# Four chained attention layers over a 256-channel map of 4096 positions

A Trainium2 kernel in raw Bass, and a series of changes to it. Each change is traced through the code, then its result is given.

For each layer, `build` runs a projection, an attention and a finish phase on raw engine queues, ordered by counted semaphores. Attention walks `U` units of 512 queries. In each unit the tensor engine issues 32 score chunks on banks 3 to 5, the scalar engine turns them into `m.probs`, and value sums gather in bank 6 or in banks 6 and 7, while vector, Pool and tensor engines share the sum of the probabilities. Between the chunks the tensor engine runs max tiles for the coming units on banks 0 to 2, the vector engine reduces them, and the row maximum is moved through `shift_bank` to become the next shift. The finish phase divides by the denominators, adds the result into `m.x`, and in layer 3 stores `m.x` to `out`.

## The inputs

The reference program's inputs, by name, type and shape:

~~~text
x: float32 [1, 256, 64, 64]
L0_conv_Wf: float32 [256, 256]
L0_conv_Wg: float32 [256, 256]
L0_conv_Wh: float32 [256, 256]
L0_conv_Wv: float32 [256, 256]
L0_conv_Wm: float32 [256, 256]
L1_conv_wq: float32 [32, 256]
L1_conv_bq: float32 [32]
L1_conv_wk: float32 [32, 256]
L1_conv_bk: float32 [32]
L1_conv_wv: float32 [256, 256]
L1_conv_bv: float32 [256]
L1_conv_gamma: float32 [1]
L2_conv_Wq: float32 [256, 256]
L2_conv_bq: float32 [256]
L2_conv_Wk: float32 [256, 256]
L2_conv_bk: float32 [256]
L2_conv_Wv: float32 [256, 256]
L2_conv_bv: float32 [256]
L2_conv_Wo: float32 [256, 256]
L2_conv_bo: float32 [256]
L3_conv_g_w: float32 [128, 256]
L3_conv_g_b: float32 [128]
L3_conv_theta_w: float32 [128, 256]
L3_conv_theta_b: float32 [128]
L3_conv_phi_w: float32 [128, 256]
L3_conv_phi_b: float32 [128]
L3_conv_W_w: float32 [256, 128]
L3_conv_W_b: float32 [256]
~~~

## The kernel

This version passes the check below. Parts that the changes do not touch are left out, as marked.

~~~python
import concourse.bass as bass
from concourse import mybir
from contextlib import ExitStack
F32 = mybir.dt.float32
F32R = mybir.dt.float32r
ALU = mybir.AluOpType
ACT = mybir.ActivationFunctionType
AX = mybir.AxisListType
C, T, P = 256, 4096, 128
CH = C // P
LB = 512
NB = T // LB
NC = T // P
GRID = 16
RING = 8
SPLIT_RING = 4
STACK32 = dict(q_parts=((0, 0, 0), (0, 32, 1), (0, 64, 0)), k_parts=((0, 0, 0), (0, 32, 0), (0, 64, 1)),
               products=((0, 0, 96),), shift=(0, 96), shift_product=0, k_slots=1, q_slots=1)
STACK64 = dict(q_parts=((0, 0, 0), (0, 64, 1), (1, 0, 0)), k_parts=((0, 0, 0), (0, 64, 0), (1, 0, 1)),
               products=((0, 0, 128), (1, 1, 64)), shift=(1, 64), shift_product=1, k_slots=2, q_slots=2)
STACK128 = dict(q_parts=((0, 0, 0), (1, 0, 1)), k_parts=((0, 0, 0), (1, 0, 1)),
                products=((0, 0, 128), (0, 1, 128), (1, 0, 128)), shift=(2, 0), shift_product=None,
                k_slots=2, q_slots=2)
PE_GROUPS = (2, 6)
NOT_PE = tuple(c for c in range(NC) if c // 4 not in PE_GROUPS and c % 4 != 2)
EVEN = tuple(range(0, NC, 2))
NOT_FOURTH = tuple(c for c in range(NC) if c % 4 != 3)
NOT_LATE = tuple(c for c in range(NC) if c not in (23, 27))
LAYERS = (
# ... lines 30 to 37 left out
K_HEADS = {8: K_COLS, 4: K_COLS + C, 1: K_COLS + 2 * C}
def wait_count(eng, sem, value):
    if isinstance(value, int) and value <= 0:
        return
    eng.wait_ge(sem, value)
class Memory:
    def __init__(self, nc, ctx):
        def sb(name, shape, dt=F32):
            return ctx.enter_context(nc.sbuf_tensor(name, shape, dt))
        self.x = sb("x", [P, CH, T])
        self.qk = sb("qk", [P, 27 * 1024], F32R)
        self.v = sb("v", [P, 8192])
        self.probs = sb("probs", [P, RING, LB])
        self.sums = sb("sums", [P, 2, 2, LB])
        self.total = sb("total", [P, LB])
        self.z = sb("z", [P, 2, LB])
        self.folded = sb("folded", [P, LB])
        self.bias = sb("bias", [P, B_COLS])
        self.const = sb("const", [P, K_COLS])
        self.rowmax = sb("rowmax", [P, 4, NB])
        self.negmax = sb("negmax", [P, 4])
        self.shift = sb("shift", [P, 4 * 2 + P - 2], F32R)
        self.ident = sb("ident", [P, P], F32R)
        self.ones2 = sb("ones2", [2, P], F32R)
        self.psum = [ctx.enter_context(nc.psum_tensor(f"bank{i}", [P, 2, LB], F32)) for i in range(4)]
        def dram(name, shape, dt):
            return nc.dram_tensor(name, shape, dt, kind="Internal").ap()
        self.q_dram = dram("q_dram", (2, C, T), F32)
        self.k_dram = dram("k_dram", (2, C, T), F32)
# ... lines 67 to 70 left out
    def bank(self, i):
        return self.psum[i // 2][:, i % 2, :]
def weights_view(m, cols):
    return m.probs[:, :, :].rearrange("p a b -> p (a b)")[:, 0:CH * cols].rearrange("p (k n) -> p k n", k=CH)
def passes(eng, trips, body):
    body(0)
    if trips > 1:
        with eng.Fori(1, trips) as trip:
            body(trip)
def project_phase(nc, sem, m, layer, w, inputs):
# ... lines 81 to 83 left out
    def slots(memory):
        return [memory[:, s * 2 * LB:(s + 1) * 2 * LB].rearrange("p (k n) -> p k n", k=2) for s in range(4)]
# ... lines 86 to 102 left out
    with nc.Block() as block:
        @block.tensor
        def _(pe):
            pe.wait_ge(w_loaded, 16 * CH)
            if layer == 0:
                pe.wait_ge(tables_loaded, 16 * 2)
            def qk_tiles(trip):
                for i in range(body):
                    if layer == 0 and i % (body // 4) == 0:
                        pe.wait_ge(x_loaded[i // (body // 4)], 16)
                    wait_count(pe, lo_done, trip * body + i - 3)
                    for k in range(CH):
                        if layer == 0:
                            lhs, rhs = m.x[:, k, i * P:(i + 1) * P], wt[:, k, 0:LB]
                        else:
                            lhs = wt[:, k, i % groups * rows:(i % groups + 1) * rows]
                            rhs = m.x[:, k, bass.ds(trip * trip_px + i // groups * LB, LB)]
                        mm = nc.tensor.matmul(m.bank(i % 4)[0:rows, :], lhs, rhs, start=k == 0, stop=k == CH - 1)
                    mm.then_inc(qk_done, 1)
            def v_tiles(trip):
                for i in range(v_body):
                    wait_count(pe, v_copied, trip * v_body + i - 3)
                    for k in range(CH):
                        if layer == 0:
                            lhs = wt[:, k, v_col + i % CH * P:v_col + (i % CH + 1) * P]
                            rhs = m.x[:, k, bass.ds(trip * (2 * LB) + i // CH * LB, LB)]
                        else:
                            lhs, rhs = m.x[:, k, i * P:(i + 1) * P], wt[:, k, v_col:v_col + v_n]
                        mm = nc.tensor.matmul(m.bank(4 + i % 4)[:, 0:v_n], lhs, rhs, start=k == 0, stop=k == CH - 1)
                    mm.then_inc(v_done, 1)
            passes(pe, trips, qk_tiles)
            passes(pe, v_trips, v_tiles)
        @block.scalar
        def _(act):
            def round_hi(trip):
                for i in range(body):
                    act.wait_ge(qk_done, trip * body + i + 1)
                    wait_count(act, qk_stored[i % 4], (trip * (body // 4) + i // 4) * (16 * stores))
                    nc.scalar.activation(qks[i % 4][0:rows, 0, :], m.bank(i % 4)[0:rows, :], ACT.Identity,
                                         bias=bias_of(i)).then_inc(hi_done, 1)
            def round_v(trip):
                for i in range(v_body):
                    act.wait_ge(v_done, trip * v_body + i + 1)
                    wait_count(act, v_stored[i % 4], (trip * (v_body // 4) + i // 4) * 16)
                    nc.scalar.activation(vs[i % 4][:, 0, 0:v_n].bitcast(F32R), m.bank(4 + i % 4)[:, 0:v_n],
                                         ACT.Copy).then_inc(v_hi_done, 1)
            passes(act, trips, round_hi)
            if cfg["split_v"]:
                passes(act, v_trips, round_v)
        @block.vector
        def _(dve):
            def round_lo(trip):
                for i in range(body):
                    dve.wait_ge(hi_done, trip * body + i + 1)
                    nc.vector.scalar_tensor_tensor(out=qks[i % 4][0:rows, 1, :], in0=m.bank(i % 4)[0:rows, :],
                                                   scalar=bias_of(i), in1=qks[i % 4][0:rows, 0, :],
                                                   op0=ALU.add, op1=ALU.subtract).then_inc(lo_done, 1)
            def copy_v(trip):
                for i in range(v_body):
                    bank = m.bank(4 + i % 4)[:, 0:v_n]
                    if cfg["split_v"]:
                        dve.wait_ge(v_hi_done, trip * v_body + i + 1)
                        nc.vector.tensor_tensor(vs[i % 4][:, 1, 0:v_n].bitcast(F32R), bank, vs[i % 4][:, 0, 0:v_n],
                                                ALU.subtract).then_inc(v_copied, 1)
                        continue
                    dve.wait_ge(v_done, trip * v_body + i + 1)
                    wait_count(dve, v_stored[i % 4], (trip * (v_body // 4) + i // 4) * 16)
                    nc.vector.tensor_copy(vs[i % 4][:, 0, 0:v_n], bank).then_inc(v_copied, 1)
            passes(dve, trips, round_lo)
            passes(dve, v_trips, copy_v)
        @block.sync
        def _(sp):
            for k in range(CH):
                sp.dma_start(wt[:, k, :], w[k * P:(k + 1) * P, :]).then_inc(w_loaded, 16)
            if layer == 0:
                x, bias, const = inputs
                sp.dma_start(m.bias[:, :], bias).then_inc(tables_loaded, 16)
                sp.dma_start(m.const[:, :], const[:, 0:K_COLS]).then_inc(tables_loaded, 16)
                for t in range(4):
                    piece = slice(t * (T // 4), (t + 1) * (T // 4))
# ... lines 183 to 217 left out
def invert(nc, dve, packed, parts, inverted):
# ... lines 219 to 222 left out
    nc.vector.tensor_tensor(parts[:, 1, :], packed, parts[:, 0, :].bitcast(F32), ALU.subtract).then_inc(inverted, 1)
def recips_in_dram(m, H, first, end):
    flat = m.recip_dram[0:2 * H * T].rearrange("(k n) -> k n", k=2)
    return flat[:, first:end].rearrange("k (p n) -> p k n", p=P)
def attention_phase(nc, sem, m, layer):
# ... lines 228 to 230 left out
    U = H * NB
# ... lines 232 to 234 left out
    col_tiles = P // width
    shift_slot, shift_row = cfg["shift"]
    b_slots = max(qs, shift_slot + 1)
    stores = 16 * (accs + 1)
    n_q, n_k = len(cfg["q_parts"]), len(cfg["k_parts"])
    split = cfg["split_v"]
    v_parts = 2 if split else 1
    add_shift = cfg["shift_product"] is None
    pool_chunks = cfg["pool_chunks"]
    pe_groups = cfg["pe_groups"]
    vec_chunks = tuple(c for c in range(NC) if c not in pool_chunks and c // 4 not in pe_groups)
    n_pool, n_vec = len(pool_chunks) - 1, max(len(vec_chunks) - 1, 0)
    group = col_tiles
    groups = NC // group
    FOLD_TILE, ADD_AT, PE_SUM_AT, RECIP_AT = 19, 7, 4, 28
    AHEAD, TILE_STEPS = 2, 28
    FOLD_AT = (FOLD_TILE - AHEAD) * TILE_STEPS // (NT - AHEAD)
    fold_rows = 2 * width if col_tiles > 1 else 1
    VALUES_AT, BEHIND = {1: 0, 2: 1, 4: 1}[group], 2 if split else 1
    copy_at = {1: 1, 2: 2, 4: 2}[group]
    fold_bank, shift_bank = m.bank(FOLD_TILE % 3), m.bank(2)
    SHIFT_AT = NC - 2
    tiles_at = [[k for k in range(AHEAD, NT) if (k - AHEAD) * TILE_STEPS // (NT - AHEAD) == c] for c in range(NC)]
    vec_at = [[j for j in range(n_vec) if min(vec_chunks[j + 1] + 2, NC - 1) == c] for c in range(NC)]
    at = 0
    def take(n):
        nonlocal at
        at += n
        return m.qk[:, at - n:at]
    k_still = take(ks * T).rearrange("p (s n) -> p s n", s=ks)
    k_move = take(2 * ks * T) if H > 1 else None
    q_still = take(qs * LB).rearrange("p (s n) -> p s n", s=qs)
    q_move = take(2 * b_slots * LB)
    if split:
        v_head, v_lo = [take(NC * dv).rearrange("p (c d) -> p c d", c=NC) for _ in range(2)]
        probs_hi, probs_lo = [take(SPLIT_RING * LB).rearrange("p (r n) -> p r n", r=SPLIT_RING) for _ in range(2)]
    else:
        v_head = m.v[:, 0:NC * dv].rearrange("p (c d) -> p c d", c=NC)
    rounded = m.shift[:, 0:8].rearrange("p (t k) -> p t k", t=4)
    def shift_spread(u):
        return m.v[:, bass.ds(u % 2 * LB, LB)]
    n_recip = (U - 1) * LB // P
    recip_packed = m.v[:, 4096:4096 + n_recip]
    recip_parts = (k_move[:, 0:2 * n_recip] if H > 1 else take(2 * n_recip)).rearrange("p (k n) -> p k n", k=2)
    def score_bank(c):
        return m.bank(3 + c % 3)
    def sum_step(chunks, engine, j):
        early, whole = m.sums[:, engine, 0, :], m.sums[:, engine, 1, :]
        n_early = len([c for c in chunks[1:] if c < FOLD_AT])
        before = m.probs[:, chunks[0] % RING, :] if j == 0 else early if j <= n_early else whole
        return early if j < n_early else whole, before, m.probs[:, chunks[j + 1] % RING, :]
# ... lines 286 to 291 left out
    def max_bank(k):
        return m.bank((k if k < FOLD_TILE else k + 1) % 3)
    pe_sum_copy = m.z[:, 1, :]
    pe_sum = m.bank(7)
    acc = [m.bank(6), m.bank(7)][0:accs]
    s = {n: sem(f"{n}{layer}") for n in (
        "ones_ready", "zeros_ready", "ident_ready", "max_ready", "max_taken", "max_chained", "shift_ready", "shift_moved", "shift_copied",
        "shift_spread", "spread_copied", "shifted",
        "scores_ready", "probs_ready", "lo_ready", "values_done", "values_copied", "pe_summed", "sum_copied", "pool_summed", "vec_summed",
        "pe_sum_added", "totals", "den_ready", "den_copied", "z_stored", "k_moving_in", "q_moving_in")}
    den_in, inverted, recip_stored = sem(f"den_in{layer}"), sem(f"inverted{layer}"), sem(f"recip_stored{layer}")
    q_still_in = [sem(f"q_still_in{layer}_{t}") for t in range(4)]
    k_still_in = [sem(f"k_still_in{layer}_{t}") for t in range(4)]
    v_in = [sem(f"v_in{layer}_{t}") for t in range(4)]
    def units(eng, unit):
        unit(0, True, 2)
        with eng.Fori(1, U - 2) as u:
            unit(u, False, 2)
        unit(U - 2, False, 1)
        unit(U - 1, False, 0)
    with nc.Block() as block:
        @block.tensor
        def _(pe):
            def max_tile(b, k):
                t, part = k // per_row, k % per_row
                if k == 0:
                    if H > 1:
                        pe.wait_ge(s["k_moving_in"], (b // NB + 1) * (16 * n_k))
                    elif isinstance(b, int) and b == 0:
                        for piece in range(4):
                            pe.wait_ge(k_still_in[piece], 16 * n_k)
                if part == 0:
                    pe.wait_ge(q_still_in[t], (b + 1) * (16 * n_q))
                if k == FOLD_TILE + 2:
                    wait_count(pe, s["den_copied"], b - 1)
                else:
                    if k == 2 and add_shift:
                        wait_count(pe, s["spread_copied"], b)
                    wait_count(pe, s["max_taken"], b * NT + k - (1 if k in (FOLD_TILE, FOLD_TILE + 1) else 2))
                for i, (sk, sq, rows) in enumerate(products):
                    mm = nc.tensor.matmul(max_bank(k), q_still[0:rows, sq, t * P:(t + 1) * P],
                                          moving_k(b, sk, rows, part * LB), start=i == 0, stop=i == len(products) - 1)
                mm.then_inc(s["max_ready"], 1)
            def shift_rows(b):
                pe.wait_ge(s["shift_ready"], b + 1)
                for t in range(4):
                    mm = nc.tensor.matmul(shift_bank[:, t * P:(t + 1) * P], m.shift[:, 2 * t:2 * t + P], m.ident[:, :],
                                          start=True, stop=True)
                mm.then_inc(s["shift_moved"], 1)
            def spread_shift(b):
                pe.wait_ge(s["shift_copied"], b + 1)
                nc.tensor.matmul(shift_bank, m.ones2[:, :], moving_q(b, shift_slot, 0, 2),
                                 start=True, stop=True).then_inc(s["shift_spread"], 1)
            def scores(u, c):
                if c == 0:
                    if not add_shift:
                        pe.wait_ge(s["shift_copied"], u + 1)
                    pe.wait_ge(s["q_moving_in"], (u + 1) * (16 * n_q))
                if c % 8 == 0:
                    pe.wait_ge(k_still_in[c // 8], (u // NB + 1) * (16 * n_k))
                wait_count(pe, s["probs_ready"], u * NC + (c - 1 if c < 2 else 0 if c == 2 else c - 2))
                out = score_bank(c)
                for i, (sk, sq, rows) in enumerate(products):
                    rows += 2 * (i == cfg["shift_product"])
                    mm = nc.tensor.matmul(out, k_still[0:rows, sk, c * P:(c + 1) * P], moving_q(u, sq, 0, rows),
                                          start=i == 0, stop=i == len(products) - 1)
                mm.then_inc(s["scores_ready"], 1)
            def values(u, g):
                pe.wait_ge(s["probs_ready"], u * NC + group * (g + 1))
# ... lines 361 to 364 left out
                if split:
                    for last, (v, p) in enumerate(((v_head, probs_hi), (v_lo, probs_hi), (v_head, probs_lo))):
                        if last == 2:
                            pe.wait_ge(s["lo_ready"], u * NC + g + 1)
                        for a in range(accs):
                            mm = nc.tensor.matmul(acc[a], v[:, g, a * P:(a + 1) * P], p[:, g % SPLIT_RING, :],
                                                  start=g == 0 and last == 0, stop=g == NC - 1 and last == 2)
                    mm.then_inc(s["values_done"], 1)
                    return
                for c in range(group * g, group * (g + 1)):
                    r = c % group * width
                    for a in range(accs):
                        mm = nc.tensor.matmul(acc[a][r:r + width, :], v_head[:, c, a * P:a * P + width],
                                              m.probs[:, c % RING, :], start=c < group, stop=c >= NC - group)
                mm.then_inc(s["values_done"], 1)
            def sum_probs(u, g):
                if g == pe_groups[0]:
                    wait_count(pe, s["sum_copied"], u)
                for c in range(group * g, group * (g + 1)):
                    r = c % group * width
                    mm = nc.tensor.matmul(pe_sum[r:r + width, :], m.const[:, K_SUM32:K_SUM32 + width],
                                          m.probs[:, c % RING, :], start=g == pe_groups[0], stop=g == pe_groups[-1])
                mm.then_inc(s["pe_summed"], 1)
            def denominators(u):
                pe.wait_ge(s["totals"], u + 1)
                pe.wait_ge(s["values_copied"], u + 1)
                if not (isinstance(u, int) and u >= U - 2):
                    pe.wait_ge(s["max_taken"], (u + 2) * NT + FOLD_TILE - 2)
                n_ones = width if col_tiles > 1 else 1
                mm = nc.tensor.matmul(fold_bank[0:n_ones, :], m.const[:, K_ONES:K_ONES + n_ones], m.total[:, :],
                                      start=True, stop=True)
                if col_tiles > 1:
                    k = K_SUM32 if width == 32 else K_SUM64
                    mm = nc.tensor.matmul(fold_bank[width:2 * width, :], m.const[:, k:k + width], m.z[:, 0, :],
                                          start=True, stop=True)
                mm.then_inc(s["den_ready"], 1)
            def unit(u, first, follow):
                last = follow == 0
                for c in range(NC):
                    scores(u, c)
                    if not last:
                        for k in tiles_at[c]:
                            if k == FOLD_TILE and not first:
                                denominators(u - 1)
                            max_tile(u + 1, k)
                    elif c == FOLD_AT:
                        denominators(u - 1)
                    if c == SHIFT_AT and not last:
                        shift_rows(u + 1)
                    if c == NC - 1 and add_shift and not last:
                        spread_shift(u + 1)
                    if c == NC - 1 and follow == 2:
                        for k in range(AHEAD):
                            max_tile(u + 2, k)
                    g = c // group
                    if c % group == VALUES_AT:
                        if g >= BEHIND:
                            values(u, g - BEHIND)
                        elif not first:
                            values(u - 1, groups + g - BEHIND)
                    if pe_groups and c % group == group - 1:
                        if g > 0 and g - 1 in pe_groups:
                            sum_probs(u, g - 1)
                        if g == 0 and groups - 1 in pe_groups and not first:
                            sum_probs(u - 1, groups - 1)
            pe.wait_ge(s["ones_ready"], 1)
            pe.wait_ge(s["zeros_ready"], 1)
            pe.wait_ge(s["ident_ready"], 1)
            for k in range(NT):
                max_tile(0, k)
            shift_rows(0)
            if add_shift:
                spread_shift(0)
            for k in range(AHEAD):
                max_tile(1, k)
            units(pe, unit)
            for g in range(groups - BEHIND, groups):
                values(U - 1, g)
            if groups - 1 in pe_groups:
                sum_probs(U - 1, groups - 1)
            denominators(U - 1)
        @block.scalar
        def _(act):
            def copy_shift(u):
                act.wait_ge(s["shift_moved"], u + 1)
                nc.scalar.activation(moving_q(u, shift_slot, shift_row, shift_row + 2), shift_bank[0:2, :],
                                     ACT.Copy).then_inc(s["shift_copied"], 1)
            def copy_spread(b):
                act.wait_ge(s["shift_spread"], b + 1)
                wait_count(act, s["shifted"], (b - 1) * NC)
                nc.scalar.activation(shift_spread(b), shift_bank, ACT.Copy).then_inc(s["spread_copied"], 1)
            def free_probs(u, c):
                if c % group == 0:
                    wait_count(act, s["values_done"], u * groups + (c - (SPLIT_RING if split else RING)) // group + 1)
                before = c - RING
                uu = u if before >= 0 else u - 1
                before %= NC
                if before in pool_chunks:
                    wait_count(act, s["pool_summed"], uu * n_pool + max(pool_chunks.index(before), 1))
                elif before // 4 in pe_groups:
                    wait_count(act, s["pe_summed"], uu * len(pe_groups) + pe_groups.index(before // 4) + 1)
                else:
                    wait_count(act, s["vec_summed"], uu * n_vec + max(vec_chunks.index(before), 1))
            def copy_values(u):
# ... lines 469 to 471 left out
                for a in range(accs):
                    op = nc.scalar.activation(m.z[:, a, :], acc[a], ACT.Copy)
                op.then_inc(s["values_copied"], 1)
            def copy_sum(u):
                act.wait_ge(s["pe_summed"], (u + 1) * len(pe_groups))
                wait_count(act, s["pe_sum_added"], u)
                nc.scalar.activation(pe_sum_copy, pe_sum, ACT.Copy).then_inc(s["sum_copied"], 1)
            def copy_denominators(u):
                act.wait_ge(s["den_ready"], u + 1)
                wait_count(act, s["z_stored"], u * stores)
                nc.scalar.activation(m.folded[0:fold_rows, :], fold_bank[0:fold_rows, :],
                                     ACT.Copy).then_inc(s["den_copied"], 1)
            def unit(u, first, follow):
                last = follow == 0
                for c in range(NC):
                    act.wait_ge(s["shifted"] if add_shift else s["scores_ready"], u * NC + c + 1)
                    free_probs(u, c)
                    if split:
                        nc.scalar.activation(probs_hi[:, c % SPLIT_RING, :], score_bank(c), ACT.Exp, scale=cfg["scale"])
                    nc.scalar.activation(m.probs[:, c % RING, :], score_bank(c), ACT.Exp,
                                         scale=cfg["scale"]).then_inc(s["probs_ready"], 1)
                    if c == copy_at and not first:
                        copy_values(u - 1)
                    if c == PE_SUM_AT and pe_groups and not first:
                        copy_sum(u - 1)
                    if c == FOLD_AT and not first:
                        copy_denominators(u - 1)
                    if c == SHIFT_AT and not last:
                        copy_shift(u + 1)
                    if c == NC - 1 and add_shift and not last:
                        copy_spread(u + 1)
            nc.scalar.activation(m.ident[:, :], m.const[:, K_IDENT:K_IDENT + P], ACT.Copy).then_inc(s["ident_ready"], 1)
            copy_shift(0)
            if add_shift:
                copy_spread(0)
            units(act, unit)
            copy_values(U - 1)
            if pe_groups:
# ... lines 510 to 512 left out
        def _(dve):
            def take_max(b, k):
                dve.wait_ge(s["max_ready"], b * NT + k + 1)
                if k == 0:
                    wait_count(dve, s["shift_ready"], b)
                nc.vector.reduce_max(m.rowmax[:, k // per_row, k % per_row:k % per_row + 1], max_bank(k),
                                     AX.X).then_inc(s["max_taken"], 1)
            def make_shift(b):
                dve.wait_ge(s["max_taken"], (b + 1) * NT)
                nc.vector.reduce_max(m.negmax[:, :], m.rowmax[:, :, :], AX.X).then_inc(s["max_chained"], 1)
                dve.wait_ge(s["max_chained"], b * 2 + 1)
                wait_count(dve, s["shift_moved"], b)
                nc.vector.tensor_scalar(rounded[:, :, 0], m.negmax[:, :], -1.0, None,
                                        ALU.mult).then_inc(s["max_chained"], 1)
                dve.wait_ge(s["max_chained"], b * 2 + 2)
                nc.vector.scalar_tensor_tensor(out=rounded[:, :, 1], in0=m.negmax[:, :], scalar=-1.0,
                                               in1=rounded[:, :, 0].bitcast(F32), op0=ALU.mult,
                                               op1=ALU.subtract).then_inc(s["shift_ready"], 1)
            def add(u, j):
                out, before, tile_in = sum_step(vec_chunks, 1, j)
                dve.wait_ge(s["probs_ready"], u * NC + vec_chunks[j + 1] + 1)
                wait_count(dve, s["vec_summed"], u * n_vec + j)
                wait_count(dve, s["totals"], u if vec_chunks[j + 1] >= FOLD_AT else 0)
                nc.vector.tensor_tensor(out, before, tile_in, ALU.add).then_inc(s["vec_summed"], 1)
# ... lines 537 to 541 left out
            def add_pe_sum(u):
                dve.wait_ge(s["sum_copied"], u + 1)
                dve.wait_ge(s["vec_summed"], (u + 1) * n_vec)
                whole = m.sums[:, 1, 1, :]
                nc.vector.tensor_tensor(whole, whole, pe_sum_copy, ALU.add).then_inc(s["pe_sum_added"], 1)
            def split_probs(u, c):
                dve.wait_ge(s["probs_ready"], u * NC + c + 1)
                wait_count(dve, s["values_done"], u * NC + c - SPLIT_RING + 1)
                nc.vector.tensor_tensor(probs_lo[:, c % SPLIT_RING, :], m.probs[:, c % RING, :],
                                        probs_hi[:, c % SPLIT_RING, :], ALU.subtract).then_inc(s["lo_ready"], 1)
            def unit(u, first, follow):
                last = follow == 0
                for c in range(NC):
                    if add_shift:
                        shift_scores(u, c)
                    if not last:
                        for k in tiles_at[c]:
                            take_max(u + 1, k)
                            if k == NT - 1:
                                make_shift(u + 1)
                    if c == NC - 1 and follow == 2:
                        for k in range(AHEAD):
                            take_max(u + 2, k)
                    if split and c > 0:
                        split_probs(u, c - 1)
                    elif split and not first:
                        split_probs(u - 1, NC - 1)
                    for j in vec_at[c]:
                        add(u, j)
                    if c == PE_SUM_AT + 1 and pe_groups and not first:
                        add_pe_sum(u - 1)
                    if c == RECIP_AT and last:
                        dve.wait_ge(den_in, 16)
                        invert(nc, dve, recip_packed, recip_parts, inverted)
            for k in range(NT):
                take_max(0, k)
            make_shift(0)
            for k in range(AHEAD):
                take_max(1, k)
            units(dve, unit)
            if split:
                split_probs(U - 1, NC - 1)
            if pe_groups:
                add_pe_sum(U - 1)
        @block.gpsimd
        def _(pool):
            nc.gpsimd.memset(m.shift[:, 8:].bitcast(F32), 0.0).then_inc(s["zeros_ready"], 1)
            pool.wait_ge(s["zeros_ready"], 1)
            if cfg["shift_product"] is None:
                nc.gpsimd.memset(m.ones2[:, :].bitcast(F32), 1.0).then_inc(s["ones_ready"], 1)
            else:
                nc.gpsimd.memset(k_still[shift_row:shift_row + 2, shift_slot, :].bitcast(F32), 1.0).then_inc(s["ones_ready"], 1)
            def add(u, j):
                out, before, tile_in = sum_step(pool_chunks, 0, j)
                pool.wait_ge(s["probs_ready"], u * NC + pool_chunks[j + 1] + 1)
                wait_count(pool, s["pool_summed"], u * n_pool + j)
                if pool_chunks[j + 1] >= FOLD_AT:
                    wait_count(pool, s["totals"], u)
                nc.gpsimd.tensor_tensor(out, before, tile_in, ALU.add).then_inc(s["pool_summed"], 1)
            def add_engines(u):
                pool.wait_ge(s["pool_summed"], (u + 1) * n_pool)
                if pe_groups:
                    pool.wait_ge(s["pe_sum_added"], u + 1)
                else:
                    pool.wait_ge(s["vec_summed"], (u + 1) * n_vec)
                wait_count(pool, s["den_ready"], u)
                nc.gpsimd.tensor_tensor(m.total[:, :], m.sums[:, 0, 1, :], m.sums[:, 1, 1, :],
                                        ALU.add).then_inc(s["totals"], 1)
            def unit(u, first, follow):
                last = follow == 0
                for j in range(n_pool):
                    if not first and pool_chunks[j] <= ADD_AT < pool_chunks[j + 1]:
                        add_engines(u - 1)
                    add(u, j)
            units(pool, unit)
            add_engines(U - 1)
        @block.sync
        def _(sp):
# ... lines 620 to 622 left out
            def load_q_still(b, t):
                wait_count(sp, s["max_ready"], (b - 1) * NT + (t + 1) * per_row)
                for slot, r, part in cfg["q_parts"]:
                    load_q(q_still[r:r + dq, slot, t * P:(t + 1) * P], part, b, t * P, P, q_still_in[t])
# ... lines 627 to 630 left out
            def load_k_moving(h):
                wait_count(sp, s["max_ready"], (h - 1) * (NB * NT) + 1)
                for slot, r, part in cfg["k_parts"]:
                    sp.dma_start(k_move[r:r + dq, bass.ds(h % 2 * (ks * T) + slot * T, T)].bitcast(F32),
# ... lines 635 to 643 left out
            def store_z(u):
# ... lines 645 to 649 left out
                sp.dma_start(m.den_dram[bass.ds(u * LB, LB)].rearrange("(o n) -> o n", o=1),
                             m.folded[0:1, :]).then_inc(s["z_stored"], 16)
            def unit(u, moving, still, next_head, first=False):
                if moving:
                    load_q_moving(u + 1)
                for t in range(4):
                    if t == 2 and not first:
                        store_z(u - 1)
                    if still:
                        load_q_still(u + 2, t)
                    if next_head is not None:
                        load_piece(next_head, t)
# ... lines 662 to 692 left out
def finish_phase(nc, sem, m, layer, w, const, out):
    H = LAYERS[layer]["heads"]
# ... lines 695 to 717 left out
    def x_of(n):
        if layer == 0:
            return [m.x[:, k, :].rearrange("p (c j) -> p j c", j=GRID)[:, bass.ds(n * 2, 2), :] for k in range(CH)]
        return [m.x[:, k, bass.ds(n * LB, LB)] for k in range(CH)]
    def blocks(eng, ahead, behind):
        def pair(p, last):
            ahead(p * 2 + 1, p, 1)
            behind(p * 2, 0)
# ... lines 726 to 733 left out
    with nc.Block() as block:
        @block.sync
        def _(sp):
            rows_dram = m.recip_dram[0:2 * H * T].rearrange("(h n) -> h n", h=2 * H)
            sp.dma_start(packed, m.den_dram[H * T - LB:H * T].rearrange("(p n) -> p n", p=P)).then_inc(den_in, 16)
            sp.dma_start(recip_rows[:, 0:T - LB].bitcast(F32), rows_dram[:, 0:T - LB]).then_inc(recip_in, 16)
            sp.dma_start(heads_loaded, const[0:2 * H, K_HEADS[H]:K_HEADS[H] + rh * P]).then_inc(heads_in, 16)
            if w is not None:
                for k in range(kh):
                    sp.dma_start(w_view[:, k, :], w[k * P:(k + 1) * P, :]).then_inc(w_in, 16)
            sp.wait_ge(inverted, 3)
            sp.dma_start(recips_in_dram(m, H, H * T - LB, H * T), packed_parts.bitcast(F32)).then_inc(recip_stored, 16)
            sp.wait_ge(recip_stored, 16)
            sp.dma_start(recip_rows[:, T - LB:T].bitcast(F32), rows_dram[:, T - LB:T]).then_inc(last_recip_in, 16)
            if layer == 3:
                for n in range(NB):
                    sp.wait_ge(x_done, n + 1)
                    sp.dma_start(out.rearrange("(k p) n -> p k n", p=P)[:, :, n * LB:(n + 1) * LB],
                                 m.x[:, :, n * LB:(n + 1) * LB]).then_inc(stored, 16)
                sp.wait_ge(stored, 16 * NB)
        @block.gpsimd
        def _(pool):
            def pair(p):
                for i in range(2):
                    n = p * 2 + i
                    wait_count(pool, y_ready, n - 1)
                    for k in range(zh):
                        pool.dma_start(z_in[i][:, k, :], m.z_dram[k * P:(k + 1) * P, bass.ds(n * LB, LB)]).then_inc(z_loaded[i], 16)
            passes(pool, NB // 2, pair)
        @block.tensor
        def _(pe):
            def spread_recip(n, p, i):
                if isinstance(n, int) and n == NB - 1:
                    pe.wait_ge(last_recip_in, 16)
                wait_count(pe, divided, n - 1)
                for k in range(rh):
                    mm = nc.tensor.matmul(m.psum[2 * i][:, k, :], heads_of[:, k * P:(k + 1) * P],
                                          recip_rows[:, bass.ds(n * LB, LB)], start=True, stop=True)
                mm.then_inc(spread, 1)
            def conv(n, i):
                if layer == 1:
                    return
                pe.wait_ge(y_ready, n + 1)
                wait_count(pe, x_done, n - 1)
                for o in range(CH):
                    for k in range(zh):
                        mm = nc.tensor.matmul(m.psum[2 * i + 1][:, o, :], conv_w[:, k, o * P:(o + 1) * P],
                                              y[i][:, k, :], start=k == 0, stop=k == zh - 1)
                mm.then_inc(conv_done, 1)
            if w is not None:
                pe.wait_ge(w_in, 16 * kh)
            if layer == 0:
                for k in range(CH):
                    for c in range(CH):
                        mm = nc.tensor.matmul(m.psum[3][:, k, 0:C], w_view[:, c, k * P:(k + 1) * P],
                                              w_view[:, c, C:2 * C], start=c == 0, stop=c == CH - 1)
                mm.then_inc(merged, 1)
            pe.wait_ge(heads_copied, 1)
            pe.wait_ge(recip_in, 16)
            if layer == 0:
                pe.wait_ge(merge_copied, 1)
            blocks(pe, spread_recip, conv)
        @block.scalar
        def _(act):
            act.wait_ge(heads_in, 16)
            nc.scalar.activation(heads_of, heads_loaded, ACT.Copy).then_inc(heads_copied, 1)
            if layer == 0:
                act.wait_ge(merged, 1)
                nc.scalar.activation(conv_w, m.psum[3][:, :, 0:C], ACT.Copy).then_inc(merge_copied, 1)
                return
            def add_bias(p):
                for i in range(2):
                    n = p * 2 + i
                    act.wait_ge(divided, n + 1)
                    wait_count(act, x_done if layer == 1 else conv_done, n - 1)
                    col = {1: B_L1_V, 2: B_L2_V, 3: B_L3_V}[layer]
                    for k in range(zh):
                        op = nc.scalar.activation(y[i][:, k, :], z_in[i][:, k, :], ACT.Identity,
                                                  bias=m.bias[:, col + k:col + k + 1])
                    op.then_inc(y_ready, 1)
            passes(act, NB // 2, add_bias)
        @block.vector
        def _(dve):
            def divide(n, p, i):
                dve.wait_ge(spread, n + 1)
                dve.wait_ge(z_loaded[i], (p + 1) * (16 * zh))
                if layer == 0:
                    wait_count(dve, conv_done, n - 1)
                to = z_in[i] if layer else y[i]
                for k in range(zh):
                    op = nc.vector.tensor_tensor(to[:, k, :], z_in[i][:, k, :], m.psum[2 * i][:, k % rh, :], ALU.mult)
                op.then_inc(divided, 1)
            def add_x(n, i):
                dve.wait_ge(conv_done if layer != 1 else y_ready, n + 1)
                for k, xk in enumerate(x_of(n)):
                    if layer == 0:
                        op = nc.vector.tensor_tensor(xk, m.psum[2 * i + 1][:, k, :].rearrange("p (j c) -> p j c", j=2),
                                                     xk, ALU.add)
                    elif layer == 1:
                        op = nc.vector.scalar_tensor_tensor(out=xk, in0=y[i][:, k, :], scalar=m.bias[:, B_GAMMA:B_GAMMA + 1],
                                                            in1=xk, op0=ALU.mult, op1=ALU.add)
                    else:
                        col = {2: B_L2_O, 3: B_L3_O}[layer] + k
                        op = nc.vector.scalar_tensor_tensor(out=xk, in0=m.psum[2 * i + 1][:, k, :],
                                                            scalar=m.bias[:, col:col + 1], in1=xk,
                                                            op0=ALU.add, op1=ALU.add)
                op.then_inc(x_done, 1)
            dve.wait_ge(den_in, 16)
            invert(nc, dve, packed, packed_parts, inverted)
            blocks(dve, divide, add_x)
def build(nc, x, bias, const, proj0, proj1, proj2, proj3, fin0, fin2, fin3, out):
    with ExitStack() as ctx:
        m = Memory(nc, ctx)
        held = []
        def sem(name):
            held.append(nc.alloc_semaphore(name=name))
            return held[-1]
        for layer, (proj, fin) in enumerate(((proj0, fin0), (proj1, None), (proj2, fin2), (proj3, fin3))):
            project_phase(nc, sem, m, layer, proj, (x, bias, const))
            attention_phase(nc, sem, m, layer)
            finish_phase(nc, sem, m, layer, fin, const, out)
            nc.clear_and_free_semaphores(held)
            nc.all_engine_barrier()
            held.clear()
# ... lines 858 to 868 left out
def _const_table(np):
    eye = np.eye(P, dtype=np.float32)
    sum32 = np.tile(np.eye(32, dtype=np.float32), (4, 1))
    sum64 = np.tile(np.eye(64, dtype=np.float32), (2, 1))
    heads = [np.zeros((P, C), np.float32) for _ in K_HEADS]
    for table, H in zip(heads, K_HEADS):
        table[0:2 * H] = np.tile(np.repeat(np.eye(H, dtype=np.float32), C // H, axis=1), (2, 1))
    return np.concatenate([eye, np.ones((P, P), np.float32), sum32, sum64] + heads, axis=1)
def kernel(**inputs):
# ... lines 878 to 896 left out
    args = {n: nc.dram_tensor(f"in_{n}", a.shape, F32, kind="ExternalInput").ap() for n, a in arrays.items()}
    out = nc.dram_tensor("out_x", (C, T), F32, kind="ExternalOutput").ap()
# ... lines 899 to 902 left out
~~~

## The check

Each version is built for the chip and then run in the instruction-level simulator with its race detector on. The run must end, and the outputs must be finite and agree with the reference within bounds. A version can fail by a data race (a PSUM bank conflict among them), a semaphore race, a deadlock, NaN or inf, wrong values, a read of memory that it has not written, or a refusal by the build. The simulator fills memory that was never written with NaN and refuses most reads of bytes that still belong to an earlier tile.

## Change 1, to the kernel above

~~~diff
--- before.py
+++ after.py
@@ -428,8 +428,6 @@
                         if g == 0 and groups - 1 in pe_groups and not first:
                             sum_probs(u - 1, groups - 1)
             pe.wait_ge(s["ones_ready"], 1)
-            pe.wait_ge(s["zeros_ready"], 1)
-            pe.wait_ge(s["ident_ready"], 1)
             for k in range(NT):
                 max_tile(0, k)
             shift_rows(0)
~~~

The change removes the tensor engine's opening waits on `zeros_ready` and `ident_ready`, leaving the wait on `ones_ready`. Two things are to be checked: whether some remaining wait orders the scalar engine's write of `m.ident` before `shift_rows(0)` reads it, and whether the wait on `ones_ready` orders the memset of `m.shift[:, 8:]` before that same read.

The scalar engine fills `m.ident` from `m.const` before `copy_shift(0)` and raises `ident_ready`. `shift_rows(0)` reads `m.ident[:, :]` as its moving operand behind one wait, `pe.wait_ge(s["shift_ready"], b + 1)`. That count comes from `make_shift(0)` on the vector engine, which waits on `max_taken` and `max_chained`, both its own; they are fed by `max_ready` from the tensor engine. In block 0, `max_tile` asks `den_copied` for -1 and, where `add_shift` is set, `spread_copied` for 0, and `wait_count` skips both. The 32 max tiles thus pass between two engines without any count from the scalar engine. Nothing orders the write of `m.ident` before the read: a data race.

For the zeros, Pool issues the memset of `m.shift[:, 8:]`, then holds at `pool.wait_ge(s["zeros_ready"], 1)` until it has completed, and only then issues the memset that raises `ones_ready`. A tensor engine that has seen `ones_ready` at 1 is behind both memsets. This place holds, and the race on `m.ident` remains.

Verdict: it fails with a data race.

Result: the version failed with a data race.

~~~text
RaceCondition: Single-core race (core 0)
READ(ident) without proper synchronization with prior op WRITE(ident) which is Activation instruction #33, but this READ is only synchronized with Activation instructions through #32.
Prior Instruction I-1639 : ACT Activation out=[dt.float32r@ident_set:[[128, 128], [1, 128]]] in=[dt.float32@const_set:[[352, 128], [1, 128]], 0, 1, 0] func=ActivationFunctionType.Copy  update:S[ident_ready0]++1
Current Instruction I-656 :  PE Matmult wait:S[shift_ready0]>=1 out=[dt.float32@bank1_set:[[1024, 128], [1, 128]]] in=[dt.float32r@ident_set:[[128, 128], [1, 128]], dt.float32r@shift_set:[[134, 128], [1, 128]]] start_tensor_calc=True stop_tensor_calc=True tile_size=(128, 128) tile_position=(0, 0) 
~~~

## Change 2, to the kernel above

~~~diff
--- before.py
+++ after.py
@@ -56,8 +56,7 @@
         self.const = sb("const", [P, K_COLS])
         self.rowmax = sb("rowmax", [P, 4, NB])
         self.negmax = sb("negmax", [P, 4])
-        self.shift = sb("shift", [P, 4 * 2 + P - 2], F32R)
-        self.ident = sb("ident", [P, P], F32R)
+        self.shift = sb("shift", [P, 4, 2])
         self.ones2 = sb("ones2", [2, P], F32R)
         self.psum = [ctx.enter_context(nc.psum_tensor(f"bank{i}", [P, 2, LB], F32)) for i in range(4)]
         def dram(name, shape, dt):
@@ -246,8 +245,8 @@
     n_pool, n_vec = len(pool_chunks) - 1, max(len(vec_chunks) - 1, 0)
     group = col_tiles
     groups = NC // group
-    FOLD_TILE, ADD_AT, PE_SUM_AT, RECIP_AT = 19, 7, 4, 28
-    AHEAD, TILE_STEPS = 2, 28
+    FOLD_TILE, ADD_AT, PE_SUM_AT, RECIP_AT = 16, 7, 4, 28
+    AHEAD, TILE_STEPS = 2, 29
     FOLD_AT = (FOLD_TILE - AHEAD) * TILE_STEPS // (NT - AHEAD)
     fold_rows = 2 * width if col_tiles > 1 else 1
     VALUES_AT, BEHIND = {1: 0, 2: 1, 4: 1}[group], 2 if split else 1
@@ -270,7 +269,7 @@
         probs_hi, probs_lo = [take(SPLIT_RING * LB).rearrange("p (r n) -> p r n", r=SPLIT_RING) for _ in range(2)]
     else:
         v_head = m.v[:, 0:NC * dv].rearrange("p (c d) -> p c d", c=NC)
-    rounded = m.shift[:, 0:8].rearrange("p (t k) -> p t k", t=4)
+    rounded = m.shift[:, :, :].bitcast(F32R)
     def shift_spread(u):
         return m.v[:, bass.ds(u % 2 * LB, LB)]
     n_recip = (U - 1) * LB // P
@@ -295,7 +294,7 @@
     pe_sum = m.bank(7)
     acc = [m.bank(6), m.bank(7)][0:accs]
     s = {n: sem(f"{n}{layer}") for n in (
-        "ones_ready", "zeros_ready", "ident_ready", "max_ready", "max_taken", "max_chained", "shift_ready", "shift_moved", "shift_copied",
+        "ones_ready", "max_ready", "max_taken", "max_chained", "shift_ready", "shift_moved", "shift_copied",
         "shift_spread", "spread_copied", "shifted",
         "scores_ready", "probs_ready", "lo_ready", "values_done", "values_copied", "pe_summed", "sum_copied", "pool_summed", "vec_summed",
         "pe_sum_added", "totals", "den_ready", "den_copied", "z_stored", "k_moving_in", "q_moving_in")}
@@ -335,8 +334,8 @@
             def shift_rows(b):
                 pe.wait_ge(s["shift_ready"], b + 1)
                 for t in range(4):
-                    mm = nc.tensor.matmul(shift_bank[:, t * P:(t + 1) * P], m.shift[:, 2 * t:2 * t + P], m.ident[:, :],
-                                          start=True, stop=True)
+                    mm = nc.tensor.matmul(shift_bank[0:2, t * P:(t + 1) * P], m.shift[:, t, :],
+                                          m.const[:, K_IDENT:K_IDENT + P], start=True, stop=True)
                 mm.then_inc(s["shift_moved"], 1)
             def spread_shift(b):
                 pe.wait_ge(s["shift_copied"], b + 1)
@@ -428,8 +427,6 @@
                         if g == 0 and groups - 1 in pe_groups and not first:
                             sum_probs(u - 1, groups - 1)
             pe.wait_ge(s["ones_ready"], 1)
-            pe.wait_ge(s["zeros_ready"], 1)
-            pe.wait_ge(s["ident_ready"], 1)
             for k in range(NT):
                 max_tile(0, k)
             shift_rows(0)
@@ -500,7 +497,6 @@
                         copy_shift(u + 1)
                     if c == NC - 1 and add_shift and not last:
                         copy_spread(u + 1)
-            nc.scalar.activation(m.ident[:, :], m.const[:, K_IDENT:K_IDENT + P], ACT.Copy).then_inc(s["ident_ready"], 1)
             copy_shift(0)
             if add_shift:
                 copy_spread(0)
@@ -526,7 +522,7 @@
                                         ALU.mult).then_inc(s["max_chained"], 1)
                 dve.wait_ge(s["max_chained"], b * 2 + 2)
                 nc.vector.scalar_tensor_tensor(out=rounded[:, :, 1], in0=m.negmax[:, :], scalar=-1.0,
-                                               in1=rounded[:, :, 0].bitcast(F32), op0=ALU.mult,
+                                               in1=m.shift[:, :, 0], op0=ALU.mult,
                                                op1=ALU.subtract).then_inc(s["shift_ready"], 1)
             def add(u, j):
                 out, before, tile_in = sum_step(vec_chunks, 1, j)
@@ -585,8 +581,6 @@
                 add_pe_sum(U - 1)
         @block.gpsimd
         def _(pool):
-            nc.gpsimd.memset(m.shift[:, 8:].bitcast(F32), 0.0).then_inc(s["zeros_ready"], 1)
-            pool.wait_ge(s["zeros_ready"], 1)
             if cfg["shift_product"] is None:
                 nc.gpsimd.memset(m.ones2[:, :].bitcast(F32), 1.0).then_inc(s["ones_ready"], 1)
             else:
~~~

The change makes `m.shift` a `[P, 4, 2]` tensor, multiplies it by the identity in `m.const` into `shift_bank[0:2]`, drops `m.ident` and two semaphores, and moves `FOLD_TILE` and `TILE_STEPS`. Two things are to be checked: whether `shift_rows` produces every row that `copy_shift` reads, and whether the waits around `fold_bank` and `max_bank` hold at the new `FOLD_TILE` and `FOLD_AT`.

`make_shift` puts the negated, rounded maximum and its remainder in the two columns of `m.shift[:, t, :]`. Each matmul of `shift_rows` multiplies that 128 by 2 slice by the identity, so it writes rows 0 and 1 of 128 columns; four fill `shift_bank[0:2, :]`, all that `copy_shift` reads. The fourth raises `shift_moved`, on which both `copy_shift` and the next write of `m.shift` wait. The tensor engine waited for `m.const` through `tables_loaded`.

Tile 14 uses bank 2, tile 15 bank 0, the fold bank 1, then tiles 16, 17 and 18 banks 2, 0 and 1. Tiles 16 and 17 wait for `k - 1`, which covers tiles 14 and 15. `denominators(u - 1)` waits for `max_taken` at (u + 1) * 32 + 14, so tile 13 has left bank 1. Tile 18 waits for `den_copied` at u, that fold's copy; unit 0 has no fold, and tile 16's wait covers tile 13. `FOLD_AT` is 14 * 29 // 30 = 13, tile 16's own step, and `sum_step` and the waits on `totals` in both `add` functions split the chunks by that same value. Tile 31 falls in step 28, before `SHIFT_AT` = 30.

Verdict: it passes the check.

Result: the version passed the check.

## Change 3, on top of change 2

~~~diff
--- before.py
+++ after.py
@@ -400,7 +400,8 @@
             def unit(u, first, follow):
                 last = follow == 0
                 for c in range(NC):
-                    scores(u, c)
+                    if c > 0:
+                        scores(u, c)
                     if not last:
                         for k in tiles_at[c]:
                             if k == FOLD_TILE and not first:
@@ -408,6 +409,8 @@
                             max_tile(u + 1, k)
                     elif c == FOLD_AT:
                         denominators(u - 1)
+                    if c == 0:
+                        scores(u, c)
                     if c == SHIFT_AT and not last:
                         shift_rows(u + 1)
                     if c == NC - 1 and add_shift and not last:
@@ -842,7 +845,7 @@
         def sem(name):
             held.append(nc.alloc_semaphore(name=name))
             return held[-1]
-        for layer, (proj, fin) in enumerate(((proj0, fin0), (proj1, None), (proj2, fin2), (proj3, fin3))):
+        for layer, (proj, fin) in enumerate(((proj0, fin0), (proj1, None), (proj2, fin2), (proj3, fin3))[:1]):
             project_phase(nc, sem, m, layer, proj, (x, bias, const))
             attention_phase(nc, sem, m, layer)
             finish_phase(nc, sem, m, layer, fin, const, out)
~~~

The change issues `scores(u, 0)` after the max tiles of step 0 instead of before them, and slices the layer loop in `build` with `[:1]`. Two things are to be checked: whether the layers still run include the one whose `finish_phase` stores to `out`, and whether the max tiles in `tiles_at[0]` wait on no `max_taken` count that the vector engine reaches only after `scores(u, 0)`.

The store to `out` stands under `if layer == 3:`, and `[:1]` leaves only layer 0, so `out` stays unwritten. That fault shows only when outputs are compared, after the run.

`tiles_at[0]` holds tiles 2 and 3. For block u + 1 they wait on `max_taken` at (u + 1) * 32 and (u + 1) * 32 + 1, met by tile 31 of block u and tile 0 of block u + 1, both taken before the vector engine enters unit u. No circle forms.

`max_bank(2)` and `shift_bank` are both bank 2. Under `STACK32`, `add_shift` is false, and the tensor engine's one wait for the copy out of that bank is `pe.wait_ge(s["shift_copied"], u + 1)` inside `scores(u, 0)`. It now comes after tile 2. In unit 0, tile 2 needs `max_taken` at 32, already reached before `shift_rows(0)`, so it writes bank 2 while `copy_shift(0)` reads rows 0 and 1. The Trainium skill, "PSUM — Partial Sum Buffer", calls two engines on one bank and quadrant a collision. This race is met first.

Verdict: it fails with a data race.

Result: the version failed with a data race.

~~~text
PsumBankConflict: PSUM bank conflict (core 0): Activation READ(bank1) and the earlier PE WRITE(bank1) both use PSUM bank 2, partitions 0-31, and nothing orders them: the earlier instruction is PE instruction #135 and engine Activation is only synchronized with PE instructions through #132. Two engines may not access one 2048-byte PSUM bank within the same 32-partition quadrant at the same time, reads included and whether or not their bytes overlap (here partitions 0-127 on PE and 0-1 on Activation): the bank is one single-ported RAM per partition and the hardware does not arbitrate. On trn2 the NEFF runs to completion and NRT reports TRAINIUM_NC_ERROR_TYPE_PSUM_COLLISION (NRT_EXEC_COMPLETED_WITH_ERR, code 1004), a colliding read can return corrupted data and a colliding Activation or DVE write is mostly dropped; measured for every pairing of a PE write, an Activation read or write and a DVE read or write in one block, clean across quadrants and across banks. Order the two with a semaphore wait, or put them on different banks. (neuron-cc's scheduler fences such pairs, in a pass concourse does not run; Tile serializes the accesses to each PSUM bank.)
[cut]
~~~

## Change 4, on top of change 2

~~~diff
--- before.py
+++ after.py
@@ -245,8 +245,8 @@
     n_pool, n_vec = len(pool_chunks) - 1, max(len(vec_chunks) - 1, 0)
     group = col_tiles
     groups = NC // group
-    FOLD_TILE, ADD_AT, PE_SUM_AT, RECIP_AT = 16, 7, 4, 28
-    AHEAD, TILE_STEPS = 2, 29
+    FOLD_TILE, ADD_AT, PE_SUM_AT, RECIP_AT = 19, 7, 4, 28
+    AHEAD, TILE_STEPS = 2, 28
     FOLD_AT = (FOLD_TILE - AHEAD) * TILE_STEPS // (NT - AHEAD)
     fold_rows = 2 * width if col_tiles > 1 else 1
     VALUES_AT, BEHIND = {1: 0, 2: 1, 4: 1}[group], 2 if split else 1
@@ -408,6 +408,8 @@
                             max_tile(u + 1, k)
                     elif c == FOLD_AT:
                         denominators(u - 1)
+                    if c == 0:
+                        scores(u, c)
                     if c == SHIFT_AT and not last:
                         shift_rows(u + 1)
                     if c == NC - 1 and add_shift and not last:
~~~

The change restores `FOLD_TILE` to 19 and `TILE_STEPS` to 28, and adds a call of `scores(u, c)` at `c == 0` after the max tiles, beside the existing call. Two things are to be checked: whether `scores_ready` rises by exactly `NC` per unit as its waiters count, and whether each write of `score_bank(0)` is ordered against the reads of that bank.

`scores` ends in `mm.then_inc(s["scores_ready"], 1)`. Step 0 now calls it twice, so a unit raises the count 33 times for `NC` = 32 steps, while the scalar engine under `STACK32` waits for `u * NC + c + 1`. In unit 0, step 0 asks for 1, which the first call gives. Step 1 asks for 2, which the second call of chunk 0 gives, so the Exp of chunk 1 is let through too early. That is a fault, but step 0 comes before it.

Both calls write `score_bank(0)`, bank 3. The Exp of step 0 reads that bank as soon as `scores_ready` is 1. The second call's guard is `probs_ready` at `u * NC + c - 1`, which is -1 in unit 0, and `wait_count` skips it. Its waits on `shift_copied`, `q_moving_in` and `k_still_in[0]` were met by the first call, and tiles 2 and 3 in between wait only on vector engine counts. The second write and the Exp read of bank 3 are unordered: a bank conflict.

Verdict: it fails with a data race.

Result: the version failed with a data race.

~~~text
PsumBankConflict: PSUM bank conflict (core 0): Activation READ(bank1) and the earlier PE WRITE(bank1) both use PSUM bank 3, partitions 0-31, and nothing orders them: the earlier instruction is PE instruction #138 and engine Activation is only synchronized with PE instructions through #135. Two engines may not access one 2048-byte PSUM bank within the same 32-partition quadrant at the same time, reads included and whether or not their bytes overlap (here partitions 0-127 on PE and 0-127 on Activation): the bank is one single-ported RAM per partition and the hardware does not arbitrate. On trn2 the NEFF runs to completion and NRT reports TRAINIUM_NC_ERROR_TYPE_PSUM_COLLISION (NRT_EXEC_COMPLETED_WITH_ERR, code 1004), a colliding read can return corrupted data and a colliding Activation or DVE write is mostly dropped; measured for every pairing of a PE write, an Activation read or write and a DVE read or write in one block, clean across quadrants and across banks. Order the two with a semaphore wait, or put them on different banks. (neuron-cc's scheduler fences such pairs, in a pass concourse does not run; Tile serializes the accesses to each PSUM bank.)
[cut]
~~~

## Change 5, on top of change 2

~~~diff
--- before.py
+++ after.py
@@ -245,8 +245,8 @@
     n_pool, n_vec = len(pool_chunks) - 1, max(len(vec_chunks) - 1, 0)
     group = col_tiles
     groups = NC // group
-    FOLD_TILE, ADD_AT, PE_SUM_AT, RECIP_AT = 16, 7, 4, 28
-    AHEAD, TILE_STEPS = 2, 29
+    FOLD_TILE, ADD_AT, PE_SUM_AT, RECIP_AT = 19, 7, 4, 28
+    AHEAD, TILE_STEPS = 2, 28
     FOLD_AT = (FOLD_TILE - AHEAD) * TILE_STEPS // (NT - AHEAD)
     fold_rows = 2 * width if col_tiles > 1 else 1
     VALUES_AT, BEHIND = {1: 0, 2: 1, 4: 1}[group], 2 if split else 1
@@ -303,11 +303,10 @@
     k_still_in = [sem(f"k_still_in{layer}_{t}") for t in range(4)]
     v_in = [sem(f"v_in{layer}_{t}") for t in range(4)]
     def units(eng, unit):
-        unit(0, True, 2)
-        with eng.Fori(1, U - 2) as u:
-            unit(u, False, 2)
-        unit(U - 2, False, 1)
-        unit(U - 1, False, 0)
+        unit(0, True, False)
+        with eng.Fori(1, U - 1) as u:
+            unit(u, False, False)
+        unit(U - 1, False, True)
     with nc.Block() as block:
         @block.tensor
         def _(pe):
@@ -397,10 +396,10 @@
                     mm = nc.tensor.matmul(fold_bank[width:2 * width, :], m.const[:, k:k + width], m.z[:, 0, :],
                                           start=True, stop=True)
                 mm.then_inc(s["den_ready"], 1)
-            def unit(u, first, follow):
-                last = follow == 0
+            def unit(u, first, last):
                 for c in range(NC):
-                    scores(u, c)
+                    if c > 0:
+                        scores(u, c)
                     if not last:
                         for k in tiles_at[c]:
                             if k == FOLD_TILE and not first:
@@ -408,13 +407,12 @@
                             max_tile(u + 1, k)
                     elif c == FOLD_AT:
                         denominators(u - 1)
+                    if c == 0:
+                        scores(u, c)
                     if c == SHIFT_AT and not last:
                         shift_rows(u + 1)
                     if c == NC - 1 and add_shift and not last:
                         spread_shift(u + 1)
-                    if c == NC - 1 and follow == 2:
-                        for k in range(AHEAD):
-                            max_tile(u + 2, k)
                     g = c // group
                     if c % group == VALUES_AT:
                         if g >= BEHIND:
@@ -432,8 +430,6 @@
             shift_rows(0)
             if add_shift:
                 spread_shift(0)
-            for k in range(AHEAD):
-                max_tile(1, k)
             units(pe, unit)
             for g in range(groups - BEHIND, groups):
                 values(U - 1, g)
@@ -478,8 +474,7 @@
                 wait_count(act, s["z_stored"], u * stores)
                 nc.scalar.activation(m.folded[0:fold_rows, :], fold_bank[0:fold_rows, :],
                                      ACT.Copy).then_inc(s["den_copied"], 1)
-            def unit(u, first, follow):
-                last = follow == 0
+            def unit(u, first, last):
                 for c in range(NC):
                     act.wait_ge(s["shifted"] if add_shift else s["scores_ready"], u * NC + c + 1)
                     free_probs(u, c)
@@ -545,8 +540,7 @@
                 wait_count(dve, s["values_done"], u * NC + c - SPLIT_RING + 1)
                 nc.vector.tensor_tensor(probs_lo[:, c % SPLIT_RING, :], m.probs[:, c % RING, :],
                                         probs_hi[:, c % SPLIT_RING, :], ALU.subtract).then_inc(s["lo_ready"], 1)
-            def unit(u, first, follow):
-                last = follow == 0
+            def unit(u, first, last):
                 for c in range(NC):
                     if add_shift:
                         shift_scores(u, c)
@@ -555,9 +549,6 @@
                             take_max(u + 1, k)
                             if k == NT - 1:
                                 make_shift(u + 1)
-                    if c == NC - 1 and follow == 2:
-                        for k in range(AHEAD):
-                            take_max(u + 2, k)
                     if split and c > 0:
                         split_probs(u, c - 1)
                     elif split and not first:
@@ -572,8 +563,6 @@
             for k in range(NT):
                 take_max(0, k)
             make_shift(0)
-            for k in range(AHEAD):
-                take_max(1, k)
             units(dve, unit)
             if split:
                 split_probs(U - 1, NC - 1)
@@ -601,8 +590,7 @@
                 wait_count(pool, s["den_ready"], u)
                 nc.gpsimd.tensor_tensor(m.total[:, :], m.sums[:, 0, 1, :], m.sums[:, 1, 1, :],
                                         ALU.add).then_inc(s["totals"], 1)
-            def unit(u, first, follow):
-                last = follow == 0
+            def unit(u, first, last):
                 for j in range(n_pool):
                     if not first and pool_chunks[j] <= ADD_AT < pool_chunks[j + 1]:
                         add_engines(u - 1)
@@ -842,7 +830,7 @@
         def sem(name):
             held.append(nc.alloc_semaphore(name=name))
             return held[-1]
-        for layer, (proj, fin) in enumerate(((proj0, fin0), (proj1, None), (proj2, fin2), (proj3, fin3))):
+        for layer, (proj, fin) in enumerate(((proj0, fin0), (proj1, None), (proj2, fin2), (proj3, fin3))[:1]):
             project_phase(nc, sem, m, layer, proj, (x, bias, const))
             attention_phase(nc, sem, m, layer)
             finish_phase(nc, sem, m, layer, fin, const, out)
~~~

The change restores `FOLD_TILE` and `TILE_STEPS`, replaces `follow` with `last`, removes the early max tiles, moves `scores(u, 0)` after step 0's tiles, and slices the layer loop with `[:1]`. Two things are to be checked: whether tiles 0 to `NT - 1` of every block are still issued and taken, and whether the layers run include the one that stores to `out`.

`tiles_at` is built from `range(AHEAD, NT)` with `AHEAD` = 2, so it holds tiles 2 to 31; tiles 0 and 1 of blocks after 0 came only from the removed loops. `max_tile` waits for its queries under `if part == 0:`, and for row 0 that is tile 0. Block 1 now begins at tile 2, which reads `q_still[..., 0:P]` after block 0's wait alone, `q_still_in[0]` at 48 with the three `q_parts` of `STACK32`. `load_q_still(1, 0)` rewrites those columns once `max_ready` is 8 and brings the count to 96. Tile 2's own wait, `max_taken` at 32, says nothing of that DMA. Matmul read and DMA write race.

Three further faults come later. Tile 2 writes bank 2 ahead of the `shift_copied` wait in `scores(u, 0)`, but reads its operand first. Tile 3 needs `max_taken` at 33, while `take_max(1, 2)` needs `max_ready` at 35 and finds 33. And `[:1]` drops layer 3, whose `finish_phase` alone stores to `out`, which shows only after the run.

Verdict: it fails with a data race.

Result: the version failed with a data race.

~~~text
RaceCondition: Single-core race (core 0)
READ(qk) without proper synchronization with prior op WRITE(qk) that updates q_still_in0_0 to 64, but this READ only waited on q_still_in0_0 >= 48. The prior op is SDMA packets on HWDGE queue of SP (qSPDynamicHW) engines 0,1,2,3,4,5,6,7,8,9,10,11,12,13,14,15 (#122 on engine 0).
Prior Instruction I-2568 :  SP DMACopy wait:S[max_ready0]>=8 out=[dt.float32@qk_set+12288:[[27648, 32], [1, 128]]] in=[dt.float32@q_dram_set+512:[[4096, 32], [1, 128]]] queue=qSPDynamicHW mode=Copy oob_is_err=True cce_op=AluOpType.bypass single_packet=False ant_dge_precooked=True  update:S[q_still_in0_0]+=16
[cut]
~~~

## Change 6, on top of change 2

~~~diff
--- before.py
+++ after.py
@@ -245,8 +245,8 @@
     n_pool, n_vec = len(pool_chunks) - 1, max(len(vec_chunks) - 1, 0)
     group = col_tiles
     groups = NC // group
-    FOLD_TILE, ADD_AT, PE_SUM_AT, RECIP_AT = 16, 7, 4, 28
-    AHEAD, TILE_STEPS = 2, 29
+    FOLD_TILE, ADD_AT, PE_SUM_AT, RECIP_AT = 19, 7, 4, 28
+    AHEAD, TILE_STEPS = 2, 28
     FOLD_AT = (FOLD_TILE - AHEAD) * TILE_STEPS // (NT - AHEAD)
     fold_rows = 2 * width if col_tiles > 1 else 1
     VALUES_AT, BEHIND = {1: 0, 2: 1, 4: 1}[group], 2 if split else 1
@@ -432,8 +432,6 @@
             shift_rows(0)
             if add_shift:
                 spread_shift(0)
-            for k in range(AHEAD):
-                max_tile(1, k)
             units(pe, unit)
             for g in range(groups - BEHIND, groups):
                 values(U - 1, g)
@@ -478,8 +476,7 @@
                 wait_count(act, s["z_stored"], u * stores)
                 nc.scalar.activation(m.folded[0:fold_rows, :], fold_bank[0:fold_rows, :],
                                      ACT.Copy).then_inc(s["den_copied"], 1)
-            def unit(u, first, follow):
-                last = follow == 0
+            def unit(u, first, last):
                 for c in range(NC):
                     act.wait_ge(s["shifted"] if add_shift else s["scores_ready"], u * NC + c + 1)
                     free_probs(u, c)
~~~

The change restores `FOLD_TILE` and `TILE_STEPS`, removes the tensor engine's opening `max_tile(1, k)` loop, and renames the scalar engine's third `unit` parameter from `follow` to `last`. Two things are to be checked: whether each `take_max(1, k)` has a `max_tile(1, k)` that raises `max_ready`, and whether the values `units` passes make `copy_shift(u + 1)` run in every unit but the final one.

The vector engine still opens with `take_max(1, 0)` and `take_max(1, 1)`, which wait for `max_ready` at 33 and 34. The tensor engine's block 0 raises it to 32, and its next tiles are 2 and 3 of block 1, in step 0 of unit 0. They supply 33 and 34, so neither call has its own tile behind it.

Tile 2 is now block 1's first tile. `max_tile` waits on `q_still_in[t]` only under `if part == 0:`, which for row 0 is tile 0. Under `STACK32` the tensor engine has seen `q_still_in[0]` at 48, block 0's queries, where block 1 needs 96. `load_q_still(1, 0)` rewrites `q_still[..., 0:P]` once `max_ready` is 8, and tile 2 reads those columns with no wait on that load; its own wait is `max_taken` at 32. That is a data race.

`units` passes 2, 2, 1 and 0, so `not last` is true on the scalar engine only in the final unit. `copy_shift(1)` never runs, and `scores(1, 0)` would wait for `shift_copied` at 2 with 1 raised. That stall, and the earlier one for the two missing tiles, lie after the race.

Verdict: it fails with a data race.

Result: the version failed with a data race.

~~~text
RaceCondition: Single-core race (core 0)
READ(qk) without proper synchronization with prior op WRITE(qk) that updates q_still_in0_0 to 64, but this READ only waited on q_still_in0_0 >= 48. The prior op is SDMA packets on HWDGE queue of SP (qSPDynamicHW) engines 0,1,2,3,4,5,6,7,8,9,10,11,12,13,14,15 (#122 on engine 0).
Prior Instruction I-3077 :  SP DMACopy wait:S[max_ready0]>=8 out=[dt.float32@qk_set+12288:[[27648, 32], [1, 128]]] in=[dt.float32@q_dram_set+512:[[4096, 32], [1, 128]]] queue=qSPDynamicHW mode=Copy oob_is_err=True cce_op=AluOpType.bypass single_packet=False ant_dge_precooked=True  update:S[q_still_in0_0]+=16
[cut]
~~~
